# A change to a kernel

A Trainium2 kernel in raw Bass. Each change is traced through the code before it is run; then its result is given, and at the end why.

## The inputs

From the reference program:

~~~python
kernel_name = 'mk_seq_preln_d1_jaxref_r4_7b5705'
_drawn_inputs = setup_inputs
def setup_inputs(seed: int=0):
    np.random.seed(seed)
    _w = jnp.asarray
    def _L0_attn_setup():
        import jax, jax.numpy as jnp
        import numpy as np
        D_MODEL = 512
        N_HEADS = 32
        N_KV_HEADS = 8
        D_K = D_MODEL // N_HEADS
        REPS = N_HEADS // N_KV_HEADS
        B, S = (2, 512)
        key = jax.random.key(seed)
        ks = jax.random.split(key, 6)
        sd = 1.0 / np.sqrt(D_MODEL)
        return {'x': jax.random.normal(ks[0], (B, S, D_MODEL), jnp.float32), 'Wq': jax.random.normal(ks[1], (D_MODEL, N_HEADS * D_K), jnp.float32) * sd, 'bq': jnp.zeros((N_HEADS * D_K,), jnp.float32), 'Wk': jax.random.normal(ks[2], (D_MODEL, N_KV_HEADS * D_K), jnp.float32) * sd, 'bk': jnp.zeros((N_KV_HEADS * D_K,), jnp.float32), 'Wv': jax.random.normal(ks[3], (D_MODEL, N_KV_HEADS * D_K), jnp.float32) * sd, 'bv': jnp.zeros((N_KV_HEADS * D_K,), jnp.float32), 'Wo': jax.random.normal(ks[4], (N_HEADS * D_K, D_MODEL), jnp.float32) * sd, 'bo': jnp.zeros((D_MODEL,), jnp.float32)}
    _L0_attn_in = _L0_attn_setup()
    def _L0_ffn_setup():
        import jax, jax.numpy as jnp
        import numpy as np
        NUM_EXPERTS_PER_TOK = 2
        key = jax.random.key(seed)
        k1, k2, k3, k4 = jax.random.split(key, 4)
        B, S, D, O, E = (4, 512, 512, 512, 8)
        x = jax.random.normal(k1, (B, S, D), dtype=jnp.float32)
        gate_w = jax.random.normal(k2, (E, D), dtype=jnp.float32) * (1.0 / np.sqrt(D))
        expert_w = jax.random.normal(k3, (E, O, D), dtype=jnp.float32) * (1.0 / np.sqrt(D))
        expert_b = jax.random.normal(k4, (E, O), dtype=jnp.float32) * 0.01
        return {'x': x, 'gate_w': gate_w, 'expert_w': expert_w, 'expert_b': expert_b}
    _L0_ffn_in = _L0_ffn_setup()
    _d = {'L0_attn_x': _L0_attn_in['x'], 'L0_attn_Wq': _L0_attn_in['Wq'], 'L0_attn_bq': _L0_attn_in['bq'], 'L0_attn_Wk': _L0_attn_in['Wk'], 'L0_attn_bk': _L0_attn_in['bk'], 'L0_attn_Wv': _L0_attn_in['Wv'], 'L0_attn_bv': _L0_attn_in['bv'], 'L0_attn_Wo': _L0_attn_in['Wo'], 'L0_attn_bo': _L0_attn_in['bo'], 'L0_ffn_gate_w': _L0_ffn_in['gate_w'], 'L0_ffn_expert_w': _L0_ffn_in['expert_w'], 'L0_ffn_expert_b': _L0_ffn_in['expert_b']}
    _x0 = _d['L0_attn_x']
    _d['L0_attn_x'] = jax.random.normal(jax.random.fold_in(jax.random.key(seed), 1), (1, 2048, 512), dtype=_x0.dtype)
    del _x0
    return _d
def setup_inputs(seed=0):
    import zlib
    import numpy as np
    out = dict(_drawn_inputs(seed))
    spreads = {'L0_attn_bq': (0.0, 0.312),
     'L0_attn_bk': (0.0, 0.8),
     'L0_attn_bv': (0.0, 0.1),
     'L0_attn_bo': (0.0, 0.1)}
    factors = {'L0_ffn_expert_b': 8.0}
    for name, (base, spread) in spreads.items():
        noise = np.random.default_rng([zlib.crc32(name.encode()), seed]).standard_normal(out[name].shape)
        drawn = base * np.exp(spread * noise) if base else spread * noise
        out[name] = jnp.asarray(drawn.astype(out[name].dtype))
    for name, factor in factors.items():
        out[name] = (out[name] * factor).astype(out[name].dtype)
    return out
~~~

## The kernel

This version passes the check below. Parts that the changes do not touch are left out, as marked.

~~~python
from contextlib import ExitStack
import concourse.bass as bass
from concourse import mybir
ALU = mybir.AluOpType
ACT = mybir.ActivationFunctionType
AX = mybir.AxisListType
F32 = mybir.dt.float32
BF16 = mybir.dt.bfloat16
U32 = mybir.dt.uint32
F32R = mybir.dt.float32r
P = 128
EPS = 1e-5
def preln_attention_moe(nc, x, Wq, bq, Wk, bk, Wv, bv, Wo, bo, gate_w, expert_w, expert_b, out):
# ... lines 14 to 17 left out
    G = KVD // DK
    REP = D // KVD
    KD = D // P
    CH = 512
    NC = T // CH
    TT = CH // P
    NKT = T // P
    NKC = T // CH
    N = G * NC
# ... lines 27 to 38 left out
    BEHIND = 2
# ... lines 40 to 46 left out
    def maximum_of(i, kt):
        return (i + 1, AHEAD + 2 * kt) if kt < SPLIT else (i + 2, 2 * (kt - SPLIT))
# ... lines 49 to 73 left out
    sums_rec = nc.dram_tensor("sums_rec", [REP, CH], F32).ap()
# ... lines 75 to 77 left out
    with ExitStack() as ctx:
        def sb(name, shape, dt=F32):
            return ctx.enter_context(nc.sbuf_tensor(name, shape, dt))
# ... lines 81 to 86 left out
        def sem(name):
            return ctx.enter_context(nc.semaphore(name))
        bank = ctx.enter_context(nc.psum_tensor("bank", [P, 8, CH], F32))
# ... lines 90 to 101 left out
        before = sb("before", [P, P])
# ... lines 103 to 121 left out
        o_acc = sb("o_acc", [P, CH])
        sums = sb("sums", [P, CH // 32])
        rec_b = sb("rec_b", [P, CH])
# ... lines 125 to 146 left out
        (o_hl,), = in_turn([("o_hl", [P, 2, CH], F32R)])
        scratch_sb = sb("scratch", [P, CH])
# ... lines 149 to 161 left out
        (xT, parts, qf), = in_turn(
            [("xT", [P, NC, KD, CH], F32), ("parts", [P, 5, 2, CH], F32R), ("qf", [P, 5, CH], F32)])
# ... lines 164 to 171 left out
        (_, x_all), (_, q_st, arena_p, k_st, v_all) = in_turn(
            [("x_gap", [P, NKT * (W - D)], F32),
             ("x_all", [P, NKT, D], F32)],
            [("q_gap", [P, NKT * (W - D)], F32),
             ("q_st", [P, SLOTS, REP, CH], F32R),
# ... lines 177 to 181 left out
        (_, at_hi2, at_lo2, at_hi0, at_lo0, at_hi1, at_lo1), (we_hi, x2T_hi, x2T_lo), (_, wo_t, _) = in_turn(
            [("we_hi_early", [P, EA, KD, D], F32R), ("at_hi2", [P, KD, CH], F32R), ("at_lo2", [P, KD, CH], F32R),
             ("at_hi0", [P, KD, CH], F32R), ("at_lo0", [P, KD, CH], F32R), ("at_hi1", [P, KD, CH], F32R),
             ("at_lo1", [P, KD, CH], F32R)],
            [("we_hi", [P, E, KD, D], F32R), ("x2T_hi", [P, 2, KD, P], F32R), ("x2T_lo", [P, 2, KD, P], F32R)],
            [("we_hi_seven", [P, E - 1, KD, D], F32R), ("wo_t", [P, KD, D], F32), ("wo_t_end", [P, KD, D], F32)])
        lgT = pad_row[:, 0:CH]
# ... lines 189 to 194 left out
        fin = [(v_flat, pad_row[:, 0:D]), (rec_b[:, :], bo_sb[:, :]), (o_acc[:, :], scratch)]
# ... lines 196 to 252 left out
        o_ready = sem("o_ready")
# ... lines 254 to 355 left out
        def _(pool):
# ... lines 357 to 383 left out
                      allow_small_or_imprecise_dtypes=True).then_inc(pool_step, 1)
            pool.wait_ge(pool_step, 13)
            pool.iota(tok_no[:, :], [[P, NKT]], base=0, channel_multiplier=1,
                      allow_small_or_imprecise_dtypes=True).then_inc(pool_step, 1)
            pool.wait_ge(pool_step, 14)
            pool.wait_ge(ident_ready, 1)
            for r in HALVES:
                for slot in range(KSLOTS):
                    pool.dma_start(k_st[r + CROW:r + ROWS, slot, :].rearrange("p (r s) -> p r s", s=P).bitcast(F32),
                                   ones[0:2, :].unsqueeze(1).to_broadcast([2, T // P, P])).then_inc(ones_ready, 16)
            pool.memset(rec_b[:, :], 1.0).then_inc(pool_step, 1)
            def place_values(g):
                pool.tensor_copy(v_cur[:, :, 0:DK], v_all[:, :, bass.ds(g * DK, DK)]).then_inc(v_ready, 1)
            for p, (c, u) in enumerate(PROJ):
                if p == EARLY + 4:
                    pool.wait_ge(parts_ready, p)
                    pool.wait_ge(v_evac, NKT // 2)
                    place_values(0)
                    pool.wait_ge(v_ready, 1)
                if p == EARLY - 1:
                    pool.dma_start(wo_raw[:, :, :], Wo.rearrange("(k p) n -> p k n", p=P)).then_inc(wo_dma, 16)
                pool.wait_ge(hi_ready, p + 1)
                pool.tensor_tensor(parts[:, u, 1, :], qf[:, u, :], parts[:, u, 0, :].bitcast(F32),
                                   ALU.subtract).then_inc(parts_ready, 1)
            pool.wait_ge(parts_stored, 16 * len(PROJ))
            pool.dma_start(bo_sb[:, :], bo.partition_broadcast(P)).then_inc(wc_dma, 16)
            pool.wait_ge(proj_full, len(PROJ))
            def load_expert(e):
                pool.dma_start(we_raw[:, bass.ds(e, 1), :, :].squeeze(1),
                               expert_w[bass.ds(e, 1)].squeeze(0).rearrange("(k p) n -> p k n", p=P)).then_inc(wc_dma, 16)
            load_expert(0)
            assert E == G
            pool.wait_ge(pool_step, 15)
            def scatter(n):
                c = n // TT
                if n == 0:
                    pool.wait_ge(fill_dma, 16 * -(-NX // FILL))
                    pool.wait_ge(tok_ready, NC - 1)
                if n % TT == 0:
                    pool.wait_ge(slots_ready, c + 1)
                    if c == NC - 1:
                        pool.wait_ge(tok_ready, NC)
                pool.wait_ge(nmr_ready, n + 1)
                for a in range(2):
                    pool.indirect_dma_start(slots_x, bass.IndirectOffsetOnAxis(ap=slot_i[:, a, n:n + 1], axis=0),
                                            x2_all[:, n, :], None).then_inc(sc_dma[c], 16)
            def shift_parts(j):
                pool.wait_ge(maxq_ready, j + 1)
                pool.tensor_scalar(negated[:, :], max_q[:, :], -1.0, None, ALU.mult).then_inc(neg_step, 1)
                pool.wait_ge(neg_step, 2 + 2 * (j - 1) + 1)
                pool.tensor_copy(parts_q[:, 0, :], negated[:, :]).then_inc(neg_step, 1)
                pool.wait_ge(neg_step, 2 + 2 * (j - 1) + 2)
                pool.tensor_tensor(parts_q[:, 1, :], negated[:, :], parts_q[:, 0, :].bitcast(F32),
# ... lines 437 to 443 stand in the diff
                                   ).then_inc(sums_dma, 16)
                pool.wait_ge(rec_ready, i)
                pool.dma_start(sums_rec.rearrange("h (a q) -> (h a) q", a=32), sums[:, :]).then_inc(rec_dma, 16)
                if i == N:
                    scatter(0)
                pool.wait_ge(rec_dma, 16 * i)
                for h in range(REP):
                    pool.dma_start(rec_b[32 * h:32 * h + DK, :], sums_rec[h].partition_broadcast(DK)).then_inc(recb_dma, 16)
                if i == N:
                    scatter(1)
                pool.wait_ge(recb_dma, 16 * REP * i)
                pool.tensor_tensor(o_acc[:, :], o_acc[:, :], rec_b[:, :], ALU.mult).then_inc(o_norm, 1)
                pool.wait_ge(o_norm, i)
                if i > 1:
                    pool.wait_ge(o_dma, 16 * REP * (i - 1))
                    pool.wait_ge(eh_dma, 16 * min(i, E * KD))
                pool.tensor_copy(o_hl[:, 0, :], o_acc[:, :]).then_inc(o_hi, 1)
                pool.wait_ge(o_hi, i)
                pool.tensor_tensor(o_hl[:, 1, :], o_acc[:, :], o_hl[:, 0, :].bitcast(F32), ALU.subtract).then_inc(o_lo, 1)
                if i < N - 1:
                    shift_parts(i + 1)
                pool.wait_ge(o_lo, 2 + i)
                for h in range(REP):
                    row = (g * REP + h) * DK
                    pool.dma_start(at_parts[:, row:row + DK, qc * CH:(qc + 1) * CH].rearrange("a d q -> d a q"),
                                   o_hl[32 * h:32 * h + DK, :, :].bitcast(F32)).then_inc(o_dma, 16)
            def split_weights(q, i):
                e, k, half = q // KD, q % KD, q % 2
                pool.wait_ge(wc_dma, 16 * (1 + e + 1))
                pool.wait_ge(o_dma, 16 * REP * i)
                pool.tensor_copy(o_hl[:, half, :], we_raw[:, e, k, :]).then_inc(eh_ready, 1)
                pool.wait_ge(eh_ready, q + 1)
                pool.tensor_tensor(we_lo[:, e, k, :], we_raw[:, e, k, :], o_hl[:, half, :].bitcast(F32),
                                   ALU.subtract).then_inc(elo_ready, 1)
                pool.dma_start(we_his[e, k], o_hl[:, half, :].bitcast(F32)).then_inc(eh_dma, 16)
            def residual(c):
                pool.wait_ge(s_full, UNITS * (N - NC + c + 1))
                pool.dma_start(x2_all[:, c * TT:(c + 1) * TT, 0:D], x_t[:, c * TT:(c + 1) * TT, :]).then_inc(xr_dma, 16)
            def add_bias_o(c):
                pool.tensor_copy(x2_all[:, c * TT:(c + 1) * TT, TOK:TOK + 1],
                                 tok_no[:, c * TT:(c + 1) * TT].unsqueeze(2)).then_inc(tok_ready, 1)
                pool.wait_ge(xr_dma, 16 * (c + 1))
                for t in range(TT):
                    tile = x2_all[:, c * TT + t, 0:D]
                    pool.tensor_tensor(tile, tile, bo_sb[:, :], ALU.add).then_inc(xb_ready, 1)
            def fill_rows(z):
                n = min(FILL, NX - z)
                if z > 0:
                    pool.wait_ge(fill_dma, 16 * (z // FILL))
                pool.dma_start(slots_x[z * P:(z + n) * P, :].rearrange("(n p) d -> p n d", p=P),
                               pad_row[:, :].unsqueeze(1).to_broadcast([P, n, W])).then_inc(fill_dma, 16)
            shift_parts(1)
            for i in range(1, N):
# ... lines 497 to 507 left out
                if i >= N - NC + 1:
                    residual(i - (N - NC) - 1)
                    add_bias_o(i - (N - NC) - 1)
            residual(NC - 1)
            divide_outputs(N)
# ... lines 513 to 529 left out
        def _(sp):
# ... lines 531 to 549 left out
            def store_parts(p):
# ... lines 551 to 553 left out
                sp.dma_start(dst[:, :, c * CH:(c + 1) * CH].rearrange("a p s -> p a s"),
# ... lines 555 to 560 left out
            def load_queries(j):
                g, qc, slot = j // NC, j % NC, j % SLOTS
                src = [q_parts[a].rearrange("(f d) s -> d f s", d=DK)[:, g * REP:(g + 1) * REP, qc * CH:(qc + 1) * CH]
# ... lines 564 to 576 left out
            def load_attention(c):
                sp.wait_ge(o_dma, 16 * REP * (N - NC + c + 1))
# ... lines 579 to 583 left out
                for a in range(2):
                    sp.dma_start(at_hl[c][a][:, :, :].bitcast(F32),
                                 at_parts[a].rearrange("(k p) t -> p k t", p=P)[:, :, c * CH:(c + 1) * CH]).then_inc(at_dma[AT_PLACE[c]], 16)
# ... lines 587 to 602 left out
            for i in range(N):
                if i < N - 1:
# ... lines 605 to 608 left out
                if i + SLOTS < N:
# ... lines 610 to 634 left out
            sp.wait_ge(pv_done, PRING // REP + NKT * N)
            load_attention(2)
            sp.wait_ge(sums_dma, 16 * REP * N)
            load_hi(0)
            sp.wait_ge(recb_dma, 16 * REP * N)
# ... lines 640 to 683 left out
            for n in range(N_NEXT, NKT):
                store_tile(n)
            sp.wait_ge(out_dma, 16 * NKT)
        @block.scalar
        def _(act):
            for s, n in ((t_evac, 2), (p_ready, 3)):
                act.sem_inc(s, n)
            act.wait_ge(consts, 1)
            act.activation(table_warm[:, 0:1], eps_sb[:, :], ACT.Sqrt)
            act.wait_ge(x_ready, 2)
            act.dma_start(wk_sb[:, :, :], Wk.rearrange("(k p) n -> p k n", p=P)).then_inc(wk_dma, 16)
            act.wait_ge(consts, 6)
            act.dma_start(wg_sb[:, :, 0:E], gate_w.rearrange("(k p) n -> p k n", p=P)).then_inc(wg_dma, 16)
            act.dma_start(wq_sb[:, :, :], Wq.rearrange("(k p) n -> p k n", p=P)).then_inc(wq_dma, 16)
            act.dma_start(bo_col[:, :], bo.rearrange("(k p) -> p k", p=P), allow_slow_non_contiguous=True).then_inc(bc_dma, 16)
            act.dma_start(wv_sb[:, :, 0:KVD], Wv.rearrange("(k p) n -> p k n", p=P)).then_inc(wv_dma, 16)
            def deviation(c):
                act.wait_ge(mv_ready, c + 1)
                act.activation(std2[:, c * TT:(c + 1) * TT], mv[:, :, 1], ACT.Sqrt, bias=eps_sb[:, 0:1]).then_inc(std_ready, 1)
            def evacuate_transposes(c):
                for t in range(TT):
                    act.wait_ge(t_full, c * TT + t + 1)
                    act.activation(xT[:, c, :, t * P:(t + 1) * P],
                                   bank[:, 6 + t % 2, :].rearrange("p (k s) -> p k s", k=KD),
                                   ACT.Copy).then_inc(t_evac, 1)
            def evacuate_projection(p):
                u = PROJ[p][1]
                act.wait_ge(proj_full, p + 1)
                bias = bk_sb[:, 0:1] if u == 0 else bq_sb[:, u - 1:u]
                act.activation(qf[:, u, :], bank[:, PROJ_BANK[p], :], ACT.Identity, bias=bias).then_inc(proj_evac, 1)
                act.wait_ge(proj_evac, p + 1)
                act.activation(parts[:, u, 0, :], qf[:, u, :], ACT.Copy).then_inc(hi_ready, 1)
            deviation(0)
            evacuate_transposes(0)
            act.wait_ge(b_dma, 32)
            deviation(1)
            for p in range(5):
                evacuate_projection(p)
            for c in range(1, NC):
                evacuate_transposes(c)
                if c < NC - 1:
                    deviation(c + 1)
                act.wait_ge(parts_stored, 16 * (4 + c))
                evacuate_projection(4 + c)
            for p in range(EARLY, LAST):
                if PROJ[p][1] == 1:
                    act.wait_ge(parts_stored, 16 * p)
                evacuate_projection(p)
                if p == EARLY + 3:
                    act.wait_ge(wo_dma, 16)
                    act.activation(wo_hi[:, :, :], wo_raw[:, :, :], ACT.Copy).then_inc(wo_split, 1)
                    act.activation(table_warm[:, 1:2], eps_sb[:, :], ACT.Exp)
# ... lines 736 to 742 stand in the diff
                    if first and u == REP + 2:
                        evacuate_projection(LAST)
                    if not first and u == REP * (BEHIND - 1) + 3:
                        copy_outputs(i)
                    act.wait_ge(s_full, UNITS * i + u + 1)
                    if u % REP == 0:
                        act.wait_ge(pv_done, NKT * i + u // REP + 1)
                    act.activation(probs[:, u % PRING, :], bank[:, ring_bank(i, ("score", u)), :],
                                   ACT.Exp, scale=SCALE).then_inc(p_ready, 1)
            for i in range(N):
                round_(i)
            copy_outputs(N)
            def hi(dst, src):
                return act.activation(dst, src, ACT.Copy)
            def logits_evac(k):
                act.wait_ge(lg_full, k + 1)
                act.activation(lgT, bank[:, LG_BANK, :], ACT.Copy).then_inc(lgT_ready, 1)
            def deviation2(n):
                act.wait_ge(var_ready, n + 1)
                act.activation(std2[:, n:n + 1], mv2[:, n, 1:2], ACT.Sqrt, bias=eps_sb[:, 0:1]).then_inc(std2_ready, 1)
            for n in range(NKT):
                if n in LOGITS_AT:
                    logits_evac(LOGITS_AT[n])
                deviation2(n)
            def transposed_hi(s):
                q, b = number(s), ring(s, 2)
                act.wait_ge(xt_full, q + 1)
                hi(x2T_hi[:, b, :, :], bank[:, XT_BANK + b, :].rearrange("p (k s) -> p k s", k=KD)).then_inc(xt_hi, 1)
            def normalise_slots(s):
                b = ring(s)
                act.wait_ge(xs_dma[b], lap(s) * 16 + 16)
                act.activation(xs[:, b, 0:D], xs[:, b, 0:D], ACT.Identity, bias=xs[:, b, NMR:NMR + 1],
                               scale=xs[:, b, RSTD:RSTD + 1]).then_inc(xsn_ready, 1)
            def difference_exp(s):
                b = ring(s)
                act.activation(gate_d[:, b, :], xs[:, b, DIFF:DIFF + 1], ACT.Exp, scale=xs[:, b, RSTD:RSTD + 1]).then_inc(diff_exp, 1)
            def output_evac(s):
                n, b = number(s), ring(s)
                act.wait_ge(y_full, n + 1)
                act.wait_ge(gate_ready, n + 1)
                if not first_pass(s):
                    act.wait_ge(y_dma[b], lap(s) * 16)
                act.activation(ys[:, b, :], bank[:, b, :], ACT.Identity, scale=gate[:, b, :]).then_inc(y_evac, 1)
            def slot_step(s):
                last = isinstance(s, int) and s >= NS - 2
                if not last and s != S1 - 2:
                    normalise_slots(later(s, 2))
                if s != NS - 1:
                    transposed_hi(later(s, 1))
                    difference_exp(later(s, 1))
                output_evac(s)
                if s == S1 - 2:
# ... lines 795 to 807 left out
        def _(pe):
            pe.wait_ge(ident_ready, 1)
            pe.wait_ge(consts, 6)
            def transpose_chunk(c):
                for t in range(TT):
                    pe.wait_ge(xn_ready, c * TT + t + 1)
                    pe.wait_ge(t_evac, c * TT + t + 1)
                    for k in range(KD):
                        mm = pe.transpose(bank[:, 6 + t % 2, k * P:(k + 1) * P], xn[:, t, k * P:(k + 1) * P], ident[:, :])
                    mm.then_inc(t_full, 1)
            def projection_step(p, k):
# ... lines 819 to 823 left out
                mm = pe.matmul(bank[:, PROJ_BANK[p], :], w, xT[:, c, k, :], start=(k == 0), stop=(k == KD - 1))
                if k == KD - 1:
                    mm.then_inc(proj_full, 1)
            for c in range(NC):
# ... lines 828 to 830 left out
                if c == 0:
                    pe.wait_ge(wg_dma, 16)
                    pe.wait_ge(pool_step, 4)
                    for k in range(KD):
                        mm = pe.matmul(bank[:, 5, 304:304 + E], ones[:, :], wg_sb[:, k, 0:E], start=(k == 0),
# ... lines 836 to 849 left out
            for k in range(KD):
                mm = pe.matmul(bank[:, 5, 304:304 + E], bo_col[:, k:k + 1].to_broadcast([P, P]), wg_sb[:, k, 0:E],
                               start=(k == 0), stop=(k == KD - 1))
            mm.then_inc(bg_full, 1)
            for b in range(NKT // 2):
# ... lines 855 to 858 left out
                for t in range(2):
                    c, q = b // 2, (b % 2 * 2 + t) * P
                    for k in range(KD):
                        mm = pe.matmul(bank[:, 4 + b % 2, t * GV:(t + 1) * GV], xT[:, c, k, q:q + P],
                                       wv_sb[:, k, :], start=(k == 0), stop=(k == KD - 1))
                mm.then_inc(v_full, 1)
            def max_half(j, m, q):
                h, qt, half = m // (2 * TT), m // 2 % TT, m % 2
# ... lines 867 to 869 left out
                return pe.matmul(bank[:, 2 + 2 * (m % 2) + q, :], q_st[r:r + CROW, j % SLOTS, h, qt * P:(qt + 1) * P],
                                 k_st[r:r + CROW, key_slot(j // NC), (2 * half + q) * CH:(2 * half + q + 1) * CH],
# ... lines 872 to 879 left out
            def score_unit(i, u):
                kt, h = u // REP, u % REP
                ring_bank_free(i, ("score", u))
                r = HALVES[h % 2]
                pe.matmul(bank[:, ring_bank(i, ("score", u)), :], k_st[r:r + ROWS, key_slot(i // NC), kt * P:(kt + 1) * P],
                          q_st[r:r + ROWS, i % SLOTS, h, :], start=True, stop=True).then_inc(s_full, 1)
            def value_product(i, kt, part):
                if part == 0:
                    pe.wait_ge(p_ready, len(SBANKS) + UNITS * i + REP * (kt + 1))
                half = slice(part * CH // 2, (part + 1) * CH // 2)
                for h in range(REP):
                    mm = pe.matmul(bank[32 * h:32 * h + 32, 6, half], v_cur[:, kt, :],
                                   probs[:, (REP * kt + h) % PRING, half],
                                   start=(kt == 0 and part == 0), stop=(kt == NKT - 1 and part == 1),
# ... lines 894 to 915 left out
            def turn_wo(j):
                if j == 0:
                    pe.wait_ge(wo_dma, 16)
                    pe.wait_ge(m_done, 2 + MUNITS * N)
                for k in range(KD):
                    mm = pe.transpose(bank[:, 2 + j, k * P:(k + 1) * P], wo_raw[:, k, j * P:(j + 1) * P], ident[:, :])
                mm.then_inc(woT_full, 1)
            def wo_gates(part):
                if part == 0:
                    pe.wait_ge(woT_evac, KD)
                    for j in range(KD):
                        mm = pe.matmul(bank[32 * j:32 * j + 32, LG_BANK, :], wg_sb[:, j, :], wo_t[:, j, :],
                                       start=True, stop=True)
                    mm.then_inc(wq_full, 1)
                else:
                    pe.wait_ge(wq_evac, 1)
                    for k in range(KD):
                        mm = pe.matmul(bank[:, RK_BANK, k * 32:(k + 1) * 32], lgT[:, k * P:(k + 1) * P], quarters[:, :],
                                       start=True, stop=True)
                    mm.then_inc(ww_full, 1)
            def gate_logits(k):
# ... lines 937 to 939 left out
                    pe.wait_ge(lgT_ready, k)
                pe.wait_ge(at_dma[AT_PLACE[k]], at_count(k))
                for part in range(2):
                    for d in range(KD):
                        mm = pe.matmul(bank[32 * d:32 * d + 32, LG_BANK, :], wowc[:, d, :],
                                       at_hl[k][part][:, d, :].bitcast(F32), start=(part == 0), stop=(part == 1),
                                       skip_group_check=True)
                mm.then_inc(lg_full, 1)
            def logits_back(k):
                pe.wait_ge(lgT_ready, k + 1)
                if k > 0:
                    pe.wait_ge(rank_read, k)
                for t in range(TT):
                    n = k * TT + t
                    mm = pe.matmul(bank[:, RK_BANK, n * E:(n + 1) * E], lgT[:, t * P:(t + 1) * P], quarters[:, 0:E],
                                   start=True, stop=True)
                mm.then_inc(gl_full, 1)
            def ranks(k):
                out_ = bank[:, RK_BANK, P + k * TT * E:P + (k + 1) * TT * E]
                pe.wait_ge(chosen_ready, k + 1)
                if k in COUNTED:
                    pe.wait_ge(sum_ready, k + 1)
                    pe.matmul(bank[:, RK_BANK, 256:256 + E], ones[:, :], chosen_sum[:, k + 1, :], start=True, stop=True)
                if k > 0:
                    pe.wait_ge(sum_ready, k)
                    pe.matmul(out_.rearrange("p (n e) -> p n e", e=E), ones[:, :],
                              chosen_sum[:, k:k + 1, :].to_broadcast([P, TT, E]), start=True, stop=False)
                pe.matmul(out_, before[:, :], chosen[:, k * TT:(k + 1) * TT, :].rearrange("p n e -> p (n e)"),
                          start=(k == 0), stop=False)
                for t in range(TT - 1):
                    mm = pe.matmul(out_[:, (t + 1) * E:TT * E].rearrange("p (n e) -> p n e", e=E), ones[:, :],
                                   chosen[:, k * TT + t:k * TT + t + 1, :].to_broadcast([P, TT - 1 - t, E]),
                                   start=False, stop=(t == TT - 2))
                mm.then_inc(rank_full, 1)
            def gates_step(what, k):
                if what == "logits":
                    gate_logits(k)
                elif what == "back":
                    logits_back(k)
                else:
                    ranks(k)
            def attention_step(i, kt):
                j, m = maximum_of(i, kt)
                with_max = j < N
                if kt == 0:
                    pe.wait_ge(shift_dma, 1 + 128 * (i + 1))
                if kt == SPLIT and with_max:
                    pe.wait_ge(q_dma, 16 * NQD * (j + 1))
                    if j % NC == 0:
                        pe.wait_ge(kr_dma, 16 * NKD * (j // NC))
                def values(part):
                    if kt >= BEHIND:
# ... lines 992 to 998 stand in the diff
                    elif kt == 0:
                        projection_step(LAST, part)
                    elif part == 0:
                        projection_step(LAST, 2)
                        projection_step(LAST, 3)
                if with_max:
                    max_unit(j, m)
                score_unit(i, REP * kt)
                score_unit(i, REP * kt + 1)
                maxima_first = i > 0 and kt == BEHIND
                if with_max and maxima_first:
                    max_unit(j, m + 1)
                values(0)
                if with_max and not maxima_first:
                    max_unit(j, m + 1)
                score_unit(i, REP * kt + 2)
                score_unit(i, REP * kt + 3)
                values(1)
                if i == N - 2 and kt in TURN_WO:
                    for j in range(2):
                        turn_wo(2 * TURN_WO.index(kt) + j)
                if i == N - 2 and kt in WO_GATES:
                    wo_gates(WO_GATES.index(kt))
                if i == N - 1 and kt in GATES:
                    gates_step(*GATES[kt])
            for i in range(N):
                for kt in range(NKT):
                    attention_step(i, kt)
            for kt in range(NKT - BEHIND, NKT):
                for part in range(2):
                    value_product(N - 1, kt, part)
            def product(out_, lhs, rhs, first=True):
                terms = [(lhs[0], rhs[0]), (lhs[1], rhs[0]), (lhs[0], rhs[1])]
                for q, (a, w) in enumerate(terms):
                    for k in range(KD):
                        mm = pe.matmul(out_, a(k), w(k), start=(first and q == 0 and k == 0),
                                       stop=(q == 2 and k == KD - 1))
                return mm
            pe.wait_ge(p_ready, len(SBANKS) + UNITS * N)
            pe.wait_ge(wlo_ready, 1)
            def attention_tile(n):
                c, q = n // TT, slice(n % TT * P, (n % TT + 1) * P)
                pe.wait_ge(at_dma[AT_PLACE[c]], at_count(c))
                if n >= len(WO_BANKS):
                    pe.wait_ge(x2_ready, n - len(WO_BANKS) + 1)
                product(bank[:, WO_BANKS[n % len(WO_BANKS)], :],
                        [lambda k: at_hl[c][0][:, k, q], lambda k: at_hl[c][1][:, k, q]],
                        [lambda k: wo_hi[:, k, :], lambda k: wo_lo[:, k, :]]).then_inc(wo_full, 1)
            for n in range(NKT):
                if n in LOGITS_AT:
                    gate_logits(LOGITS_AT[n])
                attention_tile(n)
                if n in BACK_AT:
                    logits_back(BACK_AT[n])
                if n in RANKS_AT:
                    ranks(RANKS_AT[n])
            def transpose_slots(s):
                q, b, b2 = number(s), ring(s), ring(s, 2)
                pe.wait_ge(xsn_ready, q + 1)
                pe.wait_ge(xt_evac, q + 1)
                for k in range(KD):
                    mm = pe.transpose(bank[:, XT_BANK + b2, k * P:(k + 1) * P], xs[:, b, k * P:(k + 1) * P], ident[:, :])
                mm.then_inc(xt_full, 1)
            def slot_step(s):
                n, b, b2 = number(s), ring(s), ring(s, 2)
                if s == S1:
                    pe.wait_ge(list_ready, 2)
                expert = pe.value_load(expert_i[0:1, bass.ds(n, 1)], min_val=0, max_val=E - 1)
                if s != NS - 1:
                    transpose_slots(later(s, 1))
                pe.wait_ge(xt_evac, 2 + n + 1)
                pe.wait_ge(y_evac, n + 1)
                pe.wait_ge(bias_chosen, n + 1)
                pe.matmul(bank[:, b, :], bias_row[:, b2:b2 + 1].to_broadcast([P, P]), be_hl, start=True, stop=False)
                product(bank[:, b, :], [lambda k: x2T_hi[:, b2, k, :], lambda k: x2T_lo[:, b2, k, :]],
# ... lines 1074 to 1080 stand in the diff
            pe.wait_ge(list_ready, 1)
            transpose_slots(0)
            for s in range(HEAD):
                slot_step(s)
            with pe.Fori(0, LAPS) as m:
                for j in range(UNROLL):
                    slot_step((m, j))
            for s in range(REST, NS):
                slot_step(s)
        @block.vector
        def _(dve):
            for s, n in ((pv_done, PRING // REP), (m_done, 2),
                         (shift_dma, 1), (o_lo, 2), (o_ready, 1),
                         (xt_evac, 2), (y_evac, SR)):
                dve.sem_inc(s, n)
            dve.memset(eps_sb[:, :], EPS).then_inc(consts, 1)
            dve.memset(v_cur[:, :, DK:2 * DK], 1.0).then_inc(consts, 1)
            dve.memset(pad_row[:, :], 0.0).then_inc(consts, 1)
            dve.memset(wg_sb[:, :, :], 0.0).then_inc(consts, 1)
            dve.wait_ge(consts, 4)
            dve.memset(pad_row[:, TOK:TOK + 1], NO_TOKEN).then_inc(consts, 1)
            dve.wait_ge(ident_ready, 1)
            dve.reduce_sum(quarters[:, :], ident[:, :].rearrange("p (k e) -> p e k", e=32), AX.X).then_inc(consts, 1)
            def chain(s, base):
                n = [0]
                def link(ins):
                    n[0] += 1
                    ins.then_inc(s, 1)
                    dve.wait_ge(s, base + n[0])
                    dve.sem_inc(dve_passed, 1)
                return link
            STEPS_N = TT * 2 + 1
            def normalise_chunk(c):
                link = chain(step_n, STEPS_N * c)
                for t in range(TT):
                    dve.wait_ge(x_ready, t + 1 if c == 0 else TT + c)
                    link(dve.bn_stats(stats[:, t, :], x_all[:, bass.ds(c * TT + t, 1), :].squeeze(1)))
                for t in range(TT):
                    link(dve.bn_aggr(mv[:, t, :], stats[:, t, :]))
                dve.sem_inc(mv_ready, 1)
                dve.wait_ge(std_ready, c + 1)
                link(dve.reciprocal(rstd[:, :], std2[:, c * TT:(c + 1) * TT]))
                if c > 0:
                    dve.wait_ge(t_full, TT * c)
                for t in range(TT):
                    dve.tensor_scalar(xn[:, t, :], x_all[:, bass.ds(c * TT + t, 1), :].squeeze(1), mv[:, t, 0:1],
                                      rstd[:, t:t + 1], ALU.subtract, ALU.mult).then_inc(xn_ready, 1)
            def centre_gates():
                dve.wait_ge(gm_full, 1)
                dve.wait_ge(wv_dma, 16)
                sums_ = bank[:, 5, 304:304 + E].unsqueeze(1).to_broadcast([P, KD, E])
                dve.scalar_tensor_tensor(wv_sb[:, :, KVD:GV], sums_, -1.0 / D, wg_sb[:, :, 0:E], ALU.mult,
# ... lines 1133 to 1135 left out
            def evacuate_values(b):
                tiles, both = slice(2 * b, 2 * b + 2), bank[:, 4 + b % 2, 0:2 * GV].rearrange("p (t n) -> p t n", t=2)
# ... lines 1138 to 1149 left out
            dve.tensor_copy(bo_gate[:, :], bank[:, 5, 304:304 + E]).then_inc(bg_ready, 1)
# ... lines 1151 to 1154 left out
            def reduce_unit(j, m):
                dve.wait_ge(m_full, MUNITS * j + m + 1)
                dve.reduce_max(max_kc[:, m:m + 1], bank[:, 2 + 2 * (m % 2):4 + 2 * (m % 2), :].rearrange("p a s -> p (a s)"),
# ... lines 1158 to 1197 left out
            def choose_first(k):
                tiles = slice(k * TT, (k + 1) * TT)
                logits, sums_ = chosen[:, tiles, :], bank[:, RK_BANK, k * TT * E:(k + 1) * TT * E]
# ... lines 1201 to 1213 left out
            def place_rows(k):
                dve.wait_ge(rank_full, k + 1)
                rank = bank[:, RK_BANK, P + k * TT * E:P + (k + 1) * TT * E].rearrange("p (n e) -> p n e", e=E)
                link(dve.tensor_tensor(pick[:, :, :], rank, region[:, :, :], ALU.add))
                if k in COUNTED:
                    link(dve.tensor_copy(have[:, :], bank[:, RK_BANK, 256:256 + E]))
# ... lines 1220 to 1256 left out
            def next_tiles():
                tiles_for(pair_of[:, 1, 2, :], have[:, :])
            def other_tiles(part, lo=S1, hi=NS):
                mine, left = slice(lo, hi), [P, hi - lo, GROUPS * E]
                of, first, upto_pair = pair_of[:, 0], pair_of[:, 1], pair_of[:, 2]
                number_ = slot_no[:, lo - S1:hi - S1, :]
                flat = lambda pairs: pairs.rearrange("p a e -> p (a e)").unsqueeze(1).to_broadcast(left)
                if part == 0:
                    tiles_for(tiles_of[:, 1, :], have[:, :])
                    link(dve.tensor_tensor(of[:, 0:GROUPS - 1, :], first[:, 1:GROUPS, :], first[:, 0:GROUPS - 1, :], ALU.subtract))
                    link(dve.tensor_tensor(of[:, GROUPS - 1, :], tiles_of[:, 1, :], first[:, GROUPS - 1, :], ALU.subtract))
                    link(dve.tensor_tensor(pair_grid[:, :, :, :], of.unsqueeze(2).to_broadcast([P, GROUPS, E, E]),
                                           upto[:, :, :].unsqueeze(1).to_broadcast([P, GROUPS, E, E]), ALU.mult))
                    link(dve.reduce_sum(upto_pair, pair_grid[:, :, :, :], AX.X))
                    for a in range(1, GROUPS):
                        link(dve.tensor_scalar(upto_pair[:, a, :], upto_pair[:, a, :], upto_pair[:, a - 1, E - 1:E], None, ALU.add))
                elif part == 1:
                    link(dve.tensor_tensor(pair_done[:, :, :], flat(upto_pair), number_.to_broadcast(left), ALU.is_le))
                    link(dve.reduce_sum(expert_f[:, 2, mine], pair_done[:, :, :], AX.X))
                    link(dve.scalar_tensor_tensor(expert_f[:, 0, mine], pair_done[:, :, E - 1], -float(E),
                                                  expert_f[:, 2, mine], ALU.mult, ALU.add))
                    for a in range(1, GROUPS - 1):
                        link(dve.scalar_tensor_tensor(expert_f[:, 0, mine], pair_done[:, :, (a + 1) * E - 1], -float(E),
                                                      expert_f[:, 0, mine], ALU.mult, ALU.add))
                elif part == 2:
                    link(dve.tensor_tensor(pair_done[:, :, :], pair_done[:, :, :], flat(of), ALU.mult))
                    link(dve.reduce_sum(expert_f[:, 1, mine], pair_done[:, :, :], AX.X))
                    link(dve.scalar_tensor_tensor(expert_f[:, 1, mine], expert_f[:, 0, mine], float(NKT),
                                                  expert_f[:, 1, mine], ALU.mult, ALU.subtract))
                    link(dve.tensor_tensor(expert_f[:, 1, mine], expert_f[:, 1, mine], number_[:, :, 0], ALU.add))
                else:
                    link(dve.tensor_tensor(pair_done[:, :, :], expert_f[:, 2, mine].unsqueeze(2).to_broadcast(left),
                                           pair_no[:, :, :].to_broadcast(left), ALU.is_equal))
                    link(dve.tensor_tensor(pair_done[:, :, :], pair_done[:, :, :], flat(first), ALU.mult))
                    link(dve.reduce_sum(expert_f[:, 2, mine], pair_done[:, :, :], AX.X))
                    link(dve.tensor_tensor(expert_f[:, 1, mine], expert_f[:, 1, mine], expert_f[:, 2, mine], ALU.add))
                    list_out(lo, hi - lo)
            def turned_wo(j):
                dve.wait_ge(woT_full, j + 1)
                dve.tensor_copy(wo_t[:, j, :], bank[:, 2 + j, :]).then_inc(woT_evac, 1)
            def lower_wo():
                dve.wait_ge(wo_split, 1)
                dve.tensor_tensor(wo_lo[:, :, :], wo_raw[:, :, :], wo_hi[:, :, :], ALU.subtract).then_inc(wlo_ready, 1)
            def take_quarters():
                dve.wait_ge(wq_full, 1)
                dve.wait_ge(fill_dma, 16 * -(-NX // FILL))
                dve.tensor_copy(lgT, bank[:, LG_BANK, :]).then_inc(wq_evac, 1)
            def take_gates():
                both = bank[:, RK_BANK, 0:KD * 32].rearrange("p (k e) -> p k e", k=KD)
                dve.wait_ge(ww_full, 1)
                dve.tensor_copy(wowc[:, :, :], both).then_inc(ww_ready, 1)
            def logits_evac(k):
                dve.wait_ge(lg_full, k + 1)
# ... lines 1310 to 1315 stand in the diff
                last = i_is(N - 1)
                for kt in range(NKT):
                    for half in range(2):
# ... lines 1319 to 1324 stand in the diff
                        turn_shift(i + 1)
                    if kt == SPLIT - 1 and not last:
                        combine_max(i + 1)
                        dve.wait_ge(maxq_ready, i + 2)
            round_(0)
            with dve.Fori(1, N - 2) as i:
                round_(i)
            round_(N - 2)
            for j in range(KD):
                turned_wo(j)
            take_quarters()
            take_gates()
            lower_wo()
            logits_evac(0)
            reciprocal_sums(N - 1)
            choose_first(0)
            choose_second(0)
            logits_evac(1)
            place_rows(0)
            choose_first(1)
            choose_second(1)
            place_rows(1)
            dve.wait_ge(shift_dma, 1 + 128 * N)
            full_tiles()
            full_tiles_taken()
            def residual_add(n):
                tile = x2_all[:, n, 0:D]
                dve.wait_ge(wo_full, n + 1)
                dve.wait_ge(xb_ready, n + 1)
                dve.tensor_tensor(tile, bank[:, WO_BANKS[n % len(WO_BANKS)], :], tile, ALU.add).then_inc(x2_ready, 1)
            def statistics(n):
                dve.wait_ge(x2_ready, n + 1)
                dve.bn_stats(stats2[:, :], x2_all[:, n, 0:D]).then_inc(stats_ready, 1)
                dve.wait_ge(stats_ready, n + 1)
                dve.bn_aggr(mv2[:, n, :], stats2[:, :]).then_inc(var_ready, 1)
            def scaling(n):
                rstd2, nmr2 = x2_all[:, n, RSTD:RSTD + 1], x2_all[:, n, NMR:NMR + 1]
                dve.wait_ge(std2_ready, n + 1)
                dve.reciprocal(rstd2, std2[:, n:n + 1]).then_inc(rstd_ready, 1)
                dve.wait_ge(rstd_ready, n + 1)
                dve.scalar_tensor_tensor(nmr2, mv2[:, n, 0:1], -1.0, rstd2, ALU.mult, ALU.mult).then_inc(nmr_ready, 1)
            def biases_zero():
                dve.wait_ge(o_norm, N)
                dve.memset(be_raw, 0.0).then_inc(be_zero, 1)
            def biases_split():
                lower = slice(BLO, BROWS)
                dve.wait_ge(be_dma, 32)
                dve.wait_ge(o_dma, 16 * REP * N)
                link(dve.tensor_copy(be_hl, be_raw))
                dve.tensor_tensor(be_hl[lower, :], be_raw[lower, :], be_hl[lower, :].bitcast(F32),
                                  ALU.subtract).then_inc(be_ready, 1)
            for n in range(NKT):
                residual_add(n)
                statistics(n)
                if n == 0:
                    reciprocal_sums(N)
# ... lines 1381 to 1395 left out
            def transposed_lo(s):
                q, b = number(s), ring(s, 2)
                dve.wait_ge(xt_hi, q + 1)
                dve.tensor_tensor(x2T_lo[:, b, :, :], bank[:, XT_BANK + b, :].rearrange("p (k s) -> p k s", k=KD),
# ... lines 1400 to 1478 left out
~~~

## The check

Each version is built for the chip and then run in the instruction-level simulator with its race detector on. The run must end, and the outputs must be finite and agree with the reference within bounds. A version can fail by a data race, a semaphore race, a deadlock, NaN or inf, wrong values, a read of memory that it has not written, or a refusal by the build. The simulator fills memory that was never written with NaN and refuses most reads of bytes that still belong to an earlier tile.

## Change 1, to the kernel above

~~~diff
--- before.py
+++ after.py
@@ -437,7 +437,7 @@
                                    ALU.subtract).then_inc(neg_ready, 1)
             def divide_outputs(i):
                 g, qc = (i - 1) // NC, (i - 1) % NC
-                pool.wait_ge(o_ready, i + 1)
+                pool.wait_ge(o_ready, 1 + 2 * i)
                 for h in range(REP):
                     row = 32 * h + DK
                     pool.dma_start(sums[32 * h:32 * h + 32, :], o_acc[row:row + 1, :].rearrange("o (a q) -> o a q", a=32)
@@ -736,7 +736,10 @@
             def copy_outputs(i):
                 act.wait_ge(pv_done, PRING // REP + NKT * i)
                 act.wait_ge(o_lo, 1 + i)
-                act.activation(o_acc[:, :], bank[:, 6, :], ACT.Copy).then_inc(o_ready, 1)
+                if i == N:
+                    act.activation(o_acc[:, :], bank[:, 6, :], ACT.Copy).then_inc(o_ready, 2)
+                else:
+                    act.activation(o_acc[:, 0:CH // 2], bank[:, 6, 0:CH // 2], ACT.Copy).then_inc(o_ready, 1)
             def round_(i):
                 first = isinstance(i, int) and i == 0
                 for u in range(UNITS):
@@ -992,7 +995,7 @@
                         if kt == BEHIND and part == 0:
                             pe.wait_ge(v_ready, i // NC + 1)
                             pe.wait_ge(proj_evac, len(PROJ))
-                            pe.wait_ge(o_ready, i + 1)
+                            pe.wait_ge(o_ready, 1 + 2 * i)
                         value_product(i, kt - BEHIND, part)
                     elif i > 0:
                         value_product(i - 1, NKT + kt - BEHIND, part)
@@ -1074,7 +1077,7 @@
                         [lambda k: we_hi[:, bass.ds(expert, 1), k, :].squeeze(1),
                          lambda k: we_lo[:, bass.ds(expert, 1), k, :].squeeze(1)], first=False).then_inc(y_full, 1)
             pe.wait_ge(x2_ready, NKT)
-            pe.wait_ge(o_ready, N + 1)
+            pe.wait_ge(o_ready, 1 + 2 * N)
             pe.wait_ge(elo_ready, E * KD)
             pe.wait_ge(hi_dma, 16 * E)
             pe.wait_ge(be_ready, 1)
@@ -1310,6 +1313,9 @@
                 if k > 0:
                     dve.wait_ge(gl_full, k)
                 dve.tensor_copy(lgT, bank[:, LG_BANK, :]).then_inc(lgT_ready, 1)
+            def copy_outputs(i):
+                dve.wait_ge(o_ready, 2 * i)
+                dve.tensor_copy(o_acc[:, CH // 2:CH], bank[:, 6, CH // 2:CH]).then_inc(o_ready, 1)
             def round_(i):
                 def i_is(n):
                     return isinstance(i, int) and i == n
@@ -1319,6 +1325,8 @@
                         j, m = maximum_of(i, kt)
                         if not isinstance(i, int) or j < N:
                             reduce_unit(j, m + half)
+                        if kt == BEHIND - 1 and half == 1 and not i_is(0):
+                            copy_outputs(i)
                         if kt == 5 and half == 0 and not i_is(0):
                             reciprocal_sums(i)
                     if kt == TURN and not last:
~~~

### Trace

1. The hunks in order.
 - Pool `divide_outputs(i)`: the wait on `o_ready` goes from `i + 1` to `1 + 2 * i`.
 - ACT `copy_outputs(i)`: for `i == N` the whole bank 6 goes to `o_acc` with an increment of 2; otherwise columns 0:256 only, with an increment of 1.
 - PE `attention_step`: the wait before `value_product(i, 0, 0)` goes to `1 + 2 * i`.
 - PE before the slot section: the wait goes to `1 + 2 * N`.
 - DVE gains `copy_outputs(i)`: it waits for `o_ready` at `2 * i`, copies columns 256:512 of bank 6 to `o_acc`, and increments by 1.
 - DVE `round_(i)` calls it at `kt == BEHIND - 1`, `half == 1`, unless `i` is the integer 0.

2. Sizes. The inputs give T = 2048, D = 512, KVD = 128, DK = 16. So G = 8, REP = 4, NC = 4, N = 32, NKT = 16, with `BEHIND = 2`. The DVE prologue gives `o_ready` the value 1 through `(o_ready, 1)`.

3. Pool wait, first trips. Before copy 1 the value is 1. ACT's half makes 2; DVE's wait is `2 * 1` = 2, and its half makes 3. Pool's `divide_outputs(1)` waits for 1 + 2 = 3. For i = 10 the value starts at 19, ACT makes 20, DVE waits for 20 and makes 21, and Pool waits for 21. The arithmetic is consistent wherever both halves run.

4. Could ACT's half i + 1 arrive before DVE's half i and meet a wait early? ACT executes `act.wait_ge(o_lo, 1 + i)`. With the initial 2 on `o_lo`, copy i + 1 needs `2 + i`, which is i increments from `divide_outputs`. The i-th of those comes after `pool.wait_ge(o_ready, 1 + 2 * i)`, so after both halves of i. The two producers alternate strictly, and no different increment can meet the wait. That closes.

5. Bank 6 and `o_acc`. ACT reads bank 6 after `act.wait_ge(pv_done, PRING // REP + NKT * i)`, so after the value products of round i - 1. DVE reads it after ACT's increment, which sits on the activation itself. The Trainium skill's PSUM page says that two engines collide on the same bank and quadrant even at disjoint columns, so this order matters, and the wait at `2 * i` supplies it. PE's next write to bank 6 follows `pe.wait_ge(o_ready, 1 + 2 * i)`. DVE's write of `o_acc` inherits ACT's `o_lo` wait, so Pool's previous reads are over. Both new operands are fp32, PSUM to SBUF, one PSUM input, legal on either engine.

6. Does DVE's place in a middle round make a cycle, say i = 10? DVE blocks after the second maximum of kt = 1. PE issues that maximum in step kt = 1 before `values(1)`, so PE goes on through score units 4 to 7 and the last value product of round 9. ACT calls `copy_outputs(i)` at `u == REP * (BEHIND - 1) + 3` = 7, and needs that product and `o_lo`. The `o_lo` increment needs `divide_outputs(9)`, which needs `reciprocal_sums(9)`, run by DVE at kt = 5 of round 9. At kt = 2 PE issues both maximum units ahead of `values(0)`; DVE reduced those of kt = 1 before its copy. No cycle shows. The free-bank test in `ring_bank_free` is left out, but ACT has consumed units up to 6 by then.

7. Which trips does DVE run? The call sites are `round_(0)`, `with dve.Fori(1, N - 2) as i: round_(i)`, and `round_(N - 2)`. With N = 32 these are 0, then the loop from 1, then 30. The line after `round_(N - 2)` is `for j in range(KD): turned_wo(j)`. Is there a round 31 on DVE? None is printed, and no omission is marked between these lines. It was not needed before: round N - 1 has no maxima left to reduce, and the reciprocal that a round 31 would have done is called on its own as `reciprocal_sums(N - 1)`.

8. ACT runs `for i in range(N): round_(i)`, so it reaches `copy_outputs(31)`. There `i == N` is false, since N is 32. ACT therefore copies columns 0:256 only and adds 1. The only full copy is `copy_outputs(N)`, after all the rounds.

9. Values at the end. After both halves of copy 30, `o_ready` is 1 + 60 = 61. ACT's half 31 makes 62. DVE has no `copy_outputs(31)`, so the second half of `o_acc` is not written and the semaphore stays at 62.

10. Who waits for 63? PE in `attention_step(31, 2)` executes `pe.wait_ge(o_ready, 1 + 2 * i)` = 63 before `value_product(31, 0, 0)`. Pool's `divide_outputs(31)` also waits for 63. The next increment would be ACT's 2 in `copy_outputs(32)`, but that waits for `pv_done` at `PRING // REP + NKT * 32`, which needs the value products that PE is holding back. ACT stalls in round 31 for the scores and value products that PE no longer issues.

11. Could a left-out DVE line add the missing increment? After `round_(N - 2)` the printed sequence runs `turned_wo`, `take_quarters`, `take_gates`, `lower_wo`, `logits_evac(0)`, then `reciprocal_sums(N - 1)`, with no call to the new copy. The next unseen region, lines 1381 to 1395, is inside the tile loop, after `residual_add(0)`. That call waits for `wo_full` from `attention_tile(0)`, which PE issues only after finishing all attention steps. Nothing there could release PE in time.

12. The final PE wait, `1 + 2 * N` = 65, assumes 31 paired copies and one full copy. The actual count would be 1 + 60 + 1 + 2 = 64, so this wait too falls short by one.

13. Weighing. The pairing, bank 6 ordering and `o_acc` reuse hold for i = 1 to 30. The certain fault is the missing DVE half for i = 31: PE and Pool wait at 63 while the semaphore rests at 62, on every schedule. No race or wrong value is reached earlier in the printed lines. The forecast is a hang in the last attention round.

Verdict before the run: it deadlocks (chance of passing: 3 in 100).

### Result

The version deadlocked.

~~~text
DeadlockException: Deadlock detected!
simulate(): machine quiescent with 10 timeline(s) still parked — deadlock:
  Core 0: ACT waits for PE, PE waits for ACT.
  The program has branches, so an instruction said to be still to come may never run.
  Core 0: ACT is stuck at I-7979 (Activation, kernel.py:753): s_full (Sem136) is 1994 and must be >= 1995. PE I-20400 (Matmult, kernel.py:887) would add 1, but comes 5 instructions after I-20394, where PE is stuck; 53 more instructions would add to it.
  Core 0: PE is stuck at I-20394 (EventSemaphore, just before kernel.py:894): o_ready (Sem149) is 62 and must be >= 63. ACT I-8101 (Activation, kernel.py:740) would add 2, but comes 68 instructions after I-7979, where ACT is stuck.
  Core 0: SP is stuck at I-2444 (EventSemaphore, just before kernel.py:585): eh_dma (Sem166) is 496 and must be >= 512. PL I-1375 (DMACopy, kernel.py:478) would add 16, but comes 20 instructions after I-1346, where PL is stuck.
  Core 0: DVE is stuck at I-23095 (TensorCopy, kernel.py:1315): lg_full (Sem191) is 0 and must be >= 1. PE I-20433 (Matmult, kernel.py:947) would add 1, but comes 31 instructions after I-20394, where PE is stuck; 3 more instructions woul
~~~

## Trying a fix

Steps 7 to 10 found this fault. PE is stuck with `o_ready` at 62 against 63: DVE has no `copy_outputs(31)`. DVE is parked in `logits_evac(0)` on `lg_full`, so the missing half belongs just before that call; it also settles the 64 against 65 of step 12.

~~~diff
--- before.py
+++ after.py
@@ -1344,4 +1344,5 @@
             take_gates()
             lower_wo()
+            copy_outputs(N - 1)
             logits_evac(0)
             reciprocal_sums(N - 1)
~~~

The message shows ACT past its half 31 and DVE past `lower_wo()`, so both reach the new copy. DVE then waits for 62 and makes 63, which releases PE and Pool; ACT's last 2 makes 65, as the final waits ask. Bank 6 is read in ACT, DVE, PE order as before. The remaining risk is a fault later in the run that the hang hid, such as a race in the tail. Chance of passing: 88 in 100.

The patched version passed the check.

The run confirms that the missing half of copy 31 was the fault; the patched version was not run on a chip. The patch cures it and keeps the split. `logits_evac(0)` now comes after that half, and the slot before `lower_wo()` looks equally open. The forecast's "Bank 6 is read in ACT, DVE, PE order" is wrong about PE: ACT and DVE read the bank, then PE writes it.

## Why change 1 failed

The deciding rule comes from the code: a semaphore wait needs an increment that can still run. Before the change ACT made every copy, in its rounds 1 to 31 and once after them, so the count did not need a DVE round 31. A chip would hang too (not run).

The trace in hindsight. The forecast before the run was right, and by the true cause. Steps 7 to 10 decided it, and the message confirms both the count and the cycle.

Step 11 is false in "The next unseen region, lines 1381 to 1395": left-out parts of functions called earlier, such as `choose_first`, also lie on that path. They cannot help, because DVE stops first at the printed `logits_evac(0)`.

Step 6 set aside the left-out `ring_bank_free`; its doubt about a middle round is settled, since ACT and PE both reached round 31.

To carry over. When a copy is divided between two engines that count on one semaphore, list the trips each engine really makes, peeled and final rounds included. Here DVE's rounds end one before ACT's, so copy 31 needed its second half from somewhere outside DVE's rounds.
